# A change to a kernel

A Trainium2 kernel in raw Bass. Each change is traced through the code before it is run; then its result is given, and at the end why.

## The inputs

From the reference program:

~~~python
kernel_name = 'mk_vit_tower_postln_d4_tok_img768_r4_233254'
~~~

The reference program's inputs, by name, type and shape:

~~~text
x: float32 [32, 3, 84, 84]
L0_tok_offset_w: float32 [512, 3, 16, 16]
L0_tok_offset_b: float32 [512]
L0_tok_dconv_w: float32 [192, 3, 16, 16]
L0_tok_bn_gamma: float32 [192]
L0_tok_bn_beta: float32 [192]
L0_attn_Wq: float32 [192, 192]
L0_attn_Wkv: float32 [192, 192]
L0_attn_Wo_ctx: float32 [192, 192]
L0_attn_bo_ctx: float32 [192]
L0_attn_Wo_lat: float32 [192, 192]
L0_attn_bo_lat: float32 [192]
L0_attn_ln_g: float32 [16]
L0_attn_ln_b: float32 [16]
L0_ffn_Wg: float32 [192, 8]
L0_ffn_W1: float32 [8, 192, 1024]
L0_ffn_W2: float32 [8, 512, 192]
L1_attn_Wq: float32 [768, 192]
L1_attn_bq: float32 [768]
L1_attn_Wk: float32 [192, 192]
L1_attn_bk: float32 [192]
L1_attn_Wv: float32 [192, 192]
L1_attn_bv: float32 [192]
L1_attn_A: float32 [16, 16]
L1_attn_id_bias: float32 [48, 16]
L1_attn_sink_scalars: float32 [48, 1, 1]
L1_attn_v_nulls: float32 [4, 192]
L1_attn_Wo: float32 [4, 192, 192]
L1_attn_bo: float32 [4, 192]
L1_ffn_Wg: float32 [8, 192]
L1_ffn_bg: float32 [8]
L1_ffn_Wqkv: float32 [576, 192]
L1_ffn_bqkv: float32 [576]
L1_ffn_Wproj: float32 [192, 192]
L1_ffn_bproj: float32 [192]
L1_ffn_A: float32 [8, 16, 192]
L1_ffn_ba: float32 [8, 16]
L1_ffn_Bm: float32 [8, 576, 16]
L1_ffn_bb: float32 [8, 576]
L2_attn_qkv_w: float32 [576, 192]
L2_attn_proj_w: float32 [192, 192]
L2_attn_proj_b: float32 [192]
L2_ffn_gate_weight: float32 [16, 192]
L2_ffn_Wg: float32 [16, 768, 192]
L2_ffn_Wu: float32 [16, 768, 192]
L2_ffn_Wd: float32 [16, 192, 768]
L2_ffn_Ws_g: float32 [384, 192]
L2_ffn_Ws_u: float32 [384, 192]
L2_ffn_Ws_d: float32 [192, 384]
L3_attn_Wq: float32 [192, 192]
L3_attn_bq: float32 [192]
L3_attn_Wk: float32 [192, 192]
L3_attn_bk: float32 [192]
L3_attn_Wv: float32 [192, 192]
L3_attn_bv: float32 [192]
L3_attn_Wp: float32 [192, 192]
L3_attn_bp: float32 [192]
L3_ffn_W_qkv: float32 [576, 192]
L3_ffn_b_qkv: float32 [576]
L3_ffn_W_gate: float32 [8, 192]
L3_ffn_b_gate: float32 [8]
L3_ffn_A: float32 [8, 16, 192]
L3_ffn_B_lora: float32 [8, 576, 16]
L3_ffn_W_proj: float32 [192, 192]
L3_ffn_b_proj: float32 [192]
~~~

## The kernel

This version passes the check below. Parts that the changes do not touch are left out, as marked.

~~~python
from contextlib import ExitStack, contextmanager
import numpy as np
import concourse.bass as bass
from concourse import mybir
F32 = mybir.dt.float32
U32 = mybir.dt.uint32
TO_INTEGER = 1.5 * 2 ** 23
ALU = mybir.AluOpType
ACT = mybir.ActivationFunctionType
AX_X = mybir.AxisListType.X
IMAGES, TOKENS, DIM = 32, 25, 192
HEADS, HEAD_DIM = 12, 16
QUAD = 32
IMG_PER_TILE = 4
P = QUAD * IMG_PER_TILE
TILES = IMAGES // IMG_PER_TILE
HALVES = 2
HALF = DIM // HALVES
GROUPS = HEADS // 4
# ... lines 20 to 22 left out
class Tower:
# ... lines 24 to 37 left out
    def sb(self, name, shape):
        return self.scope.enter_context(self.nc.sbuf_tensor(self.prefix + name, shape, F32))
# ... lines 40 to 75 left out
def finish_norm(tw, name):
# ... lines 77 to 79 left out
    with nc.Block() as block:
# ... lines 81 to 90 left out
        def _(act):
            act.wait_ge(aggregated, TILES)
            nc.scalar.activation(tw.rstd[:], tw.mean_var[:, :, 1:2], ACT.Sqrt, bias=tw.eps[:]).then_inc(rooted, 1)
def rope_attention(tw, name, w, fetch):
    nc = tw.nc
    PAIRS = TILES // 2
    IMAGES_2 = 2 * IMG_PER_TILE
    PAIR_TOKENS = IMAGES_2 * TOKENS
# ... lines 99 to 101 left out
    FIRST_Q, FIRST_K, LAST = 0, 1, 2
    scale = HEAD_DIM ** -0.5
    half = P // 2
    folded, scaled_out, ones_ready = tw.sem(name + "_folded"), tw.sem(name + "_scaled_out"), tw.sem(name + "_ones")
    tokens_cleared, ends_cleared, probs_cleared, out_cleared = (tw.sem(name + x) for x in ("_tokens_cleared", "_ends_cleared", "_probs_cleared", "_out_cleared"))
    hT_in_psum, hT_ready = tw.sem(name + "_hT_in_psum"), tw.sem(name + "_hT_ready")
    in_psum, turned, rotated = ([tw.sem(f"{name}_{x}{b}") for b in range(3)] for x in ("in_psum", "turned", "rotated"))
    last_q_rotated, k_wide, k_ready = tw.sem(name + "_last_q_rotated"), tw.sem(name + "_k_wide"), tw.sem(name + "_k_ready")
    v_in_psum, v_squared, v_summed, v_logged, v_inverse, v_spread, v_ready = (tw.sem(name + x) for x in ("_v_in_psum", "_v_squared", "_v_summed", "_v_logged", "_v_inverse", "_v_spread", "_v_ready"))
    scores_in_psum, masked, row_max, shifted, probs_ready = (tw.sem(name + x) for x in ("_scores_in_psum", "_masked", "_row_max", "_shifted", "_probs"))
    pT_in_psum, pT_ready = tw.sem(name + "_pT_in_psum"), tw.sem(name + "_pT_ready")
    out_in_psum, inv_ready, out_ready = tw.sem(name + "_out_in_psum"), tw.sem(name + "_inv_ready"), tw.sem(name + "_out_ready")
    outT_in_psum, outT_ready = tw.sem(name + "_outT_in_psum"), tw.sem(name + "_outT_ready")
    y_in_psum, y_ready = tw.sem(name + "_y_in_psum"), tw.sem(name + "_y_ready")
    with ExitStack() as ctx:
        def sb(nm, shape):
            return ctx.enter_context(nc.sbuf_tensor(name + nm, shape, F32))
        def pb(nm, shape):
            return ctx.enter_context(nc.psum_tensor(name + nm, shape, F32))
        hT = sb("hT", [P, 2, HALVES, 2, P])
        parts = sb("parts", [P, 2, 3, 2, PAIR_TOKENS])
        kr = sb("kr", [P, 2, 2, IMAGES_2, QUAD])
        qT = sb("qT", [P, 2, 2, IMAGES_2, QUAD])
        kd = sb("kd", [P, 2, 2, IMAGES_2, 4, QUAD])
        v_square = sb("v_square", [P, IMG_PER_TILE * GROUPS * HEAD_DIM])
        v_rstd = sb("v_rstd", [P, 2, IMG_PER_TILE * GROUPS])
        v_rstd_wide = sb("v_rstd_wide", [P, 2, IMG_PER_TILE * GROUPS, 4])
        v_heads = sb("v_heads", [P, 4, IMG_PER_TILE, GROUPS, 4, HEAD_DIM + 1])
        probs = sb("probs", [P, 2, GROUPS, 4, QUAD])
        pT = sb("pT", [P, 2, GROUPS, P])
        top = sb("top", [P, 2, HEADS])
# ... lines 133 to 149 stand in the diff
        block.sync(fetch)
        @block.tensor
        def _(pe):
            def turn_tokens(t):
# ... lines 154 to 160 stand in the diff
            def project(f, b):
# ... lines 162 to 171 stand in the diff
                        mm = nc.tensor.matmul(bank_of[b][:, turn * PAIR_TOKENS:(turn + 1) * PAIR_TOKENS], w["qk"][:, k, b, turn, :], tokens,
                                              start=(k == 0), stop=(k == 1))
                mm.then_inc(in_psum[b], 1)
            def project_values(t):
# ... lines 176 to 188 stand in the diff
            def score(t):
                f, z = t // 2, t % 2
                pe.wait_ge(rotated[FIRST_Q], f + 1)
# ... lines 192 to 204 stand in the diff
                pe.wait_ge(probs_ready, t + 1)
                if t >= 2:
                    pe.wait_ge(outT_ready, t - 1)
                for g in range(GROUPS):
                    mm = nc.tensor.transpose(bank_t[:, g * P:(g + 1) * P], probs[:, t % 2, g].rearrange("p a n -> p (a n)"), tw.identity[:])
                mm.then_inc(pT_in_psum, 1)
            def mix_values(t):
                pe.wait_ge(pT_ready, t + 1)
# ... lines 213 to 218 stand in the diff
                        mm = nc.tensor.matmul(bank_o[at, g * WIDE:(g + 1) * WIDE], pT[:, t % 2, g, at], v_heads[:, t % 4, j, g, :, :], start=True, stop=True)
                mm.then_inc(out_in_psum, 1)
            def turn_out(t):
                pe.wait_ge(out_ready, t + 1)
                pe.wait_ge(pT_ready, min(t + 2, TILES))
                if t:
                    pe.wait_ge(outT_ready, t)
                for k in range(HALVES):
                    mm = nc.tensor.transpose(ps_outT[:, k * P:(k + 1) * P], out[:, t % 2, k * HALF:(k + 1) * HALF], tw.identity[:])
                mm.then_inc(outT_in_psum, 1)
            def project_out(t):
                pe.wait_ge(outT_ready, t + 1)
                pe.wait_ge(out_ready, min(t + 2, TILES))
                if t:
                    pe.wait_ge(y_ready, t)
                else:
                    pe.wait_ge(scaled_out, 2)
                for c in range(2):
                    for k in range(HALVES):
                        mm = nc.tensor.matmul(ps_y, outT[:, t % 2, c, k].rearrange("q j n -> q (j n)"), w["proj"][:, c, k, :],
                                              start=(c == 0 and k == 0), stop=(c == 1 and k == 1))
# ... lines 240 to 249 stand in the diff
                if 0 <= i < TILES:
                    score(i)
                if 1 <= i <= TILES:
# ... lines 253 to 269 stand in the diff
        def _(dve):
            nc.vector.memset(hT[HALF:P], 0.0).then_inc(tokens_cleared, 1)
            nc.vector.memset(qT[:, :, :, :, TOKENS:QUAD], 0.0)
            nc.vector.memset(kd[:, :, :, :, :, TOKENS:QUAD].rearrange("p z b i a n -> p (z b i a) n"), 0.0).then_inc(ends_cleared, 1)
            sums = v_heads[:, :, :, :, :, HEAD_DIM].rearrange("p t j g a -> p (t j g) a")
            nc.vector.tensor_copy(sums, w["row_head"][:].unsqueeze(1).to_broadcast([P, 4 * IMG_PER_TILE * GROUPS, 4]))
# ... lines 276 to 279 left out
            def turn(f, b):
                dve.wait_ge(in_psum[b], f + 1)
                if f >= 2:
                    dve.wait_ge(rotated[b], f - 1)
# ... lines 284 to 297 stand in the diff
                    dve.wait_ge(v_ready, t - 1)
                nc.vector.tensor_reduce(v_rstd[:, t % 2, :], v_square[:].rearrange("p (x d) -> p x d", d=HEAD_DIM), AX_X, ALU.add).then_inc(v_summed, 1)
            def store_values(t):
                dve.wait_ge(v_inverse, t + 1)
                columns = IMG_PER_TILE * GROUPS
                nc.vector.tensor_tensor(v_rstd_wide[:, t % 2], v_rstd[:, t % 2, :].unsqueeze(2).to_broadcast([P, columns, 4]),
                                        w["row_head"][:].unsqueeze(1).to_broadcast([P, columns, 4]), ALU.mult).then_inc(v_spread, 1)
                dve.wait_ge(v_spread, t + 1)
# ... lines 306 to 312 stand in the diff
                dve.wait_ge(probs_cleared, 1)
                by_group = top[:, t % 2].rearrange("p (g a) -> p g a", g=GROUPS)
                shape = [P, GROUPS, 4, TOKENS]
# ... lines 316 to 323 stand in the diff
            def divide(t):
                dve.wait_ge(out_in_psum, t + 1)
                nc.vector.reciprocal(inv_sum[:, t % 2].unsqueeze(2), ps_o[:, :, HEAD_DIM:HEAD_DIM + 1]).then_inc(inv_ready, 1)
                dve.wait_ge(inv_ready, t + 1)
                if t >= 2:
                    dve.wait_ge(outT_in_psum, t - 1)
                nc.vector.tensor_tensor(out[:, t % 2].rearrange("p (h d) -> p h d", d=HEAD_DIM), ps_o[:, :, 0:HEAD_DIM],
                                        inv_sum[:, t % 2].unsqueeze(2).to_broadcast([P, HEADS, HEAD_DIM]), ALU.mult).then_inc(out_ready, 1)
            def add_residual(t):
                dve.wait_ge(y_in_psum, t + 1)
# ... lines 334 to 363 stand in the diff
        def _(act):
            def store_tokens(t):
# ... lines 366 to 379 stand in the diff
                act.wait_ge(v_logged, t + 1)
                nc.scalar.activation(v_rstd[:, t % 2, :], v_rstd[:, t % 2, :], ACT.Exp, scale=-0.5).then_inc(v_inverse, 1)
            def exponent(t):
                act.wait_ge(shifted, t + 1)
                x = probs[:, t % 2, :, :, 0:TOKENS].rearrange("p g a n -> p (g a) n")
                nc.scalar.activation(x, x, ACT.Exp, scale=scale).then_inc(probs_ready, 1)
            def store_probs(t):
# ... lines 387 to 389 left out
                nc.scalar.copy(pT[:, t % 2].rearrange("p g n -> p (g n)"), bank_t[:, 0:GROUPS * P]).then_inc(pT_ready, 1)
# ... lines 391 to 401 left out
            for i in range(-2, TILES + 2):
                f, z = i // 2 + 1, i % 2
                if 0 <= i < TILES:
                    square_values(i)
# ... lines 406 to 413 stand in the diff
                    store_tokens(2 * f + 2 + z)
        @block.gpsimd
        def _(pool):
            nc.gpsimd.memset(outT[:], 0.0).then_inc(out_cleared, 1)
            nc.gpsimd.memset(probs[:, :, :, :, TOKENS:QUAD].rearrange("p z g a n -> p (z g a) n"), 0.0).then_inc(probs_cleared, 1)
            def add(rows, to, f, b):
                p = parts[rows, f % 2, b]
                return nc.gpsimd.tensor_tensor(to[rows, f % 2, b // 2, :, 0:TOKENS], by_image(p[:, 0, :]), by_image(p[:, 1, :]), ALU.add)
            everything, low, high = slice(0, P), slice(0, half), slice(half, P)
            for f in range(PAIRS):
# ... lines 424 to 445 stand in the diff
    PAIR_TOKENS = 2 * IMG_PER_TILE * TOKENS
    WIDE = 4 * (HEAD_DIM + 1)
    scale = HEAD_DIM ** -0.5
    adapted, unit = kind == "adapted", kind == "unit"
# ... lines 450 to 455 left out
    q_ready, k_first, k_scaled, k_ready, k_wide = (tw.sem(name + x) for x in ("_q_ready", "_k_first", "_k_scaled", "_k_ready", "_k_wide"))
    v_in_psum, v_act, v_dve = tw.sem(name + "_v_in_psum"), tw.sem(name + "_v_act"), tw.sem(name + "_v_dve")
    scores_in_psum, row_max, shifted, probs_ready = (tw.sem(name + x) for x in ("_scores_in_psum", "_row_max", "_shifted", "_probs"))
    pT_in_psum, pT_ready = tw.sem(name + "_pT_in_psum"), tw.sem(name + "_pT_ready")
    out_in_psum, inv_ready, out_ready = tw.sem(name + "_out_in_psum"), tw.sem(name + "_inv_ready"), tw.sem(name + "_out_ready")
    outT_in_psum, outT_ready = tw.sem(name + "_outT_in_psum"), tw.sem(name + "_outT_ready")
    y_in_psum, y_ready = tw.sem(name + "_y_in_psum"), tw.sem(name + "_y_ready")
    with ExitStack() as ctx:
        def sb(nm, shape):
            return ctx.enter_context(nc.sbuf_tensor(name + nm, shape, F32))
        def pb(nm, shape):
            return ctx.enter_context(nc.psum_tensor(name + nm, shape, F32))
# ... lines 468 to 477 left out
        qT = sb("qT", [P, 2, 2, 2 * IMG_PER_TILE, QUAD])
        kd = sb("kd", [P, 2, 2, 2 * IMG_PER_TILE, 4, TOKENS])
        v_heads = sb("v_heads", [P, 4, IMG_PER_TILE, GROUPS, 4, HEAD_DIM + 1])
# ... lines 481 to 486 left out
        bank_h, bank_a, bank_b = pb("bank_h", [P, 512]), pb("bank_a", [P, 512]), pb("bank_b", [P, 512])
        bank_s, bank_t, bank_o = pb("bank_s", [P, GROUPS, 512]), pb("bank_t", [P, 512]), pb("bank_o", [P, 512])
        ps_v = bank_h[:, 0:IMG_PER_TILE * GROUPS * (HEAD_DIM + 1)].rearrange("p (x d) -> p x d", d=HEAD_DIM + 1)
        ps_s = bank_s[:, :, 0:4 * TOKENS].rearrange("p g (a n) -> p g a n", n=TOKENS)
        ps_o = bank_o[:, 0:GROUPS * WIDE].rearrange("p (h d) -> p h d", d=HEAD_DIM + 1)
        ps_outT = bank_t[0:HALF, 0:HALVES * P]
        ps_y = bank_o[:, 0:DIM]
        half = P // 2
        ps_q = (bank_a[:, 0:PAIR_TOKENS], bank_a[0:half, PAIR_TOKENS:2 * PAIR_TOKENS])
        ps_k = (bank_b[:, 0:PAIR_TOKENS], bank_a[half:P, PAIR_TOKENS:2 * PAIR_TOKENS])
        ps_down = bank_b[:, PAIR_TOKENS:2 * PAIR_TOKENS]
# ... lines 498 to 502 left out
        def image_tokens(t, k, j):
            at = slice(QUAD * j, QUAD * (j + 1))
            return given.hT[0:ROWS[k], k, t, at] if adapted else hT[0:ROWS[k], t // 2 % 2, k, t % 2, at]
# ... lines 506 to 509 left out
        def _(pe):
            def turn_tokens(f):
                pe.wait_ge(normed, 2 * f + 2)
                if f:
                    pe.wait_ge(v_act, 2 * f)
                    pe.wait_ge(v_dve, 2 * f)
                for k in range(HALVES):
                    for z in range(2):
                        mm = nc.tensor.transpose(bank_h[0:HALF, (2 * k + z) * P:(2 * k + z + 1) * P], h[:, 2 * f + z, k * HALF:(k + 1) * HALF], tw.identity[:])
                mm.then_inc(hT_in_psum, 1)
# ... lines 520 to 526 left out
            def project(f, ps, at):
                for k in range(HALVES):
                    mm = nc.tensor.matmul(ps, w["qk"][0:ROWS[k], k, at:at + P], pair_tokens(f, k), start=(k == 0), stop=(k == 1 and not adapted))
                if adapted:
                    mm = nc.tensor.matmul(ps, w["up_qk"][:, at:at + P], mixT[:, f % 2, :, 0:TOKENS], start=False, stop=True)
                return mm
            def project_queries_keys(f):
# ... lines 534 to 541 left out
                project(f, bank_b[:, 0:PAIR_TOKENS], P).then_inc(b_in_psum, 1)
                if f:
                    pe.wait_ge(q_ready, f)
                    pe.wait_ge(k_ready, f)
                project(f, bank_a[:, 0:PAIR_TOKENS], 0)
                project(f, bank_a[:, PAIR_TOKENS:2 * PAIR_TOKENS], 2 * P).then_inc(a_in_psum, 1)
            def sum_squares(f):
# ... lines 549 to 551 left out
                for x in range(2):
                    nc.tensor.matmul(bank_h[:, x * PAIR_TOKENS:(x + 1) * PAIR_TOKENS], w["same_head"][:], square[:, f % 2, x, :], start=True, stop=True)
                nc.tensor.matmul(bank_b[:, PAIR_TOKENS:2 * PAIR_TOKENS], w["same_head"][:], square[:, f % 2, 2, :], start=True, stop=True).then_inc(sums_in_psum, 1)
            def project_values(t):
# ... lines 556 to 564 left out
                for j in range(IMG_PER_TILE):
                    for k in range(HALVES):
                        for a in range(4):
                            mm = nc.tensor.matmul(ps_v[QUAD * a:QUAD * (a + 1), GROUPS * j:GROUPS * (j + 1), :], image_tokens(t, k, j), w["v"][0:ROWS[k], k, a, :],
                                                  start=(k == 0), stop=(k == 1 and not adapted))
                    if adapted:
                        for a in range(4):
                            mm = nc.tensor.matmul(ps_v[QUAD * a:QUAD * (a + 1), GROUPS * j:GROUPS * (j + 1), :], mixT[:, t // 2 % 2, t % 2 * IMG_PER_TILE + j, :],
                                                  w["up_v"][:, a, :], start=False, stop=True)
                mm.then_inc(v_in_psum, 1)
            def score(t):
                f, z = t // 2, t % 2
                pe.wait_ge(q_ready, f + 1)
                pe.wait_ge(k_ready, f + 1)
# ... lines 579 to 582 left out
                for g in range(GROUPS):
                    rows = slice(half, P) if g == 1 else slice(0, half)
                    for j in range(IMG_PER_TILE):
                        mm = nc.tensor.matmul(bank_s[QUAD * j:QUAD * (j + 1), g, 0:4 * TOKENS], qT[rows, f % 2, g // 2, z * IMG_PER_TILE + j, :],
                                              kd[rows, f % 2, g // 2, z * IMG_PER_TILE + j, :, :], start=True, stop=True)
                mm.then_inc(scores_in_psum, 1)
# ... lines 589 to 595 left out
            def mix_values(t):
# ... lines 597 to 599 left out
                if t >= 2:
                    pe.wait_ge(y_ready, t - 1)
                for g in range(GROUPS):
                    for j in range(IMG_PER_TILE):
                        at = slice(QUAD * j, QUAD * (j + 1))
                        mm = nc.tensor.matmul(bank_o[at, g * WIDE:(g + 1) * WIDE], pT[:, t % 2, g, at], v_heads[:, t % 4, j, g, :, :], start=True, stop=True)
                mm.then_inc(out_in_psum, 1)
            def turn_out(t):
                pe.wait_ge(out_ready, t + 1)
# ... lines 609 to 614 left out
            def project_out(t):
                pe.wait_ge(outT_ready, t + 1)
                pe.wait_ge(out_ready, min(t + 2, TILES))
                if t:
                    pe.wait_ge(y_ready, t)
                nc.tensor.matmul(ps_y, outT[:, t % 2, 0, :], w["proj"][0:HALF + 1, 0, :], start=True, stop=False)
                nc.tensor.matmul(ps_y, outT[0:HALF, t % 2, 1, :], w["proj"][0:HALF, 1, :], start=False, stop=True).then_inc(y_in_psum, 1)
# ... lines 622 to 625 left out
            for i in range(-2, TILES + 2):
                f, z = i // 2 + 1, i % 2
                ahead = f < PAIRS
# ... lines 629 to 647 left out
        def _(dve):
# ... lines 649 to 654 left out
            if unit:
# ... lines 656 to 660 left out
                nc.vector.tensor_tensor(by_head, by_head, mean[:].unsqueeze(2).to_broadcast([HALF, HALVES * 2 * HEADS, HEAD_DIM]), ALU.subtract).then_inc(centred, 1)
            nc.vector.memset(outT[HALF:HALF + 1, :, 0], 1.0).then_inc(ones_ready, 1)
            def mix_adapters(f):
                dve.wait_ge(down_in_psum, f + 1)
                dve.wait_ge(cleared, 4)
                if f >= 2:
                    dve.wait_ge(v_in_psum, 2 * f - 2)
# ... lines 668 to 674 left out
            def store_keys(f):
                if f >= 2:
                    dve.wait_ge(scores_in_psum, 2 * f - 2)
                    if unit:
                        dve.wait_ge(k_wide, f - 1)
                if unit:
                    dve.wait_ge(inverse, 2 * f + 2)
                    nc.vector.tensor_tensor(k_unit[:, f % 2, 0], ps_k[0], inv_std[:, f % 2, 1], ALU.mult).then_inc(k_first, 1)
                    nc.vector.tensor_tensor(k_unit[half:P, f % 2, 1], ps_k[1], inv_std[half:P, f % 2, 2], ALU.mult).then_inc(k_scaled, 1)
                    nc.vector.tensor_tensor(qT[:, f % 2, 0, :, 0:TOKENS], by_image(ps_q[0]), by_image(inv_std[:, f % 2, 0]), ALU.mult)
                    nc.vector.tensor_tensor(qT[0:half, f % 2, 1, :, 0:TOKENS], by_image(ps_q[1]), by_image(inv_std[0:half, f % 2, 2]), ALU.mult).then_inc(q_ready, 1)
                    dve.wait_ge(k_scaled, f + 1)
                    diagonal(slice(half, P), f, 1, k_unit[half:P, f % 2, 1]).then_inc(k_ready, 1)
                else:
# ... lines 689 to 691 left out
                    diagonal(slice(half, P), f, 1, ps_k[1]).then_inc(k_ready, 1)
            def store_values(t):
                dve.wait_ge(v_in_psum, t + 1)
# ... lines 695 to 701 left out
            def shift(t):
                dve.wait_ge(scores_in_psum, t + 1)
                dve.wait_ge(cleared, 4)
                by_group = top[:, t % 2].rearrange("p (g a) -> p g a", g=GROUPS)
                nc.vector.tensor_reduce(by_group, ps_s, AX_X, ALU.max).then_inc(row_max, 1)
# ... lines 707 to 711 left out
            def divide(t):
                dve.wait_ge(out_in_psum, t + 1)
                nc.vector.reciprocal(inv_sum[:, t % 2].unsqueeze(2), ps_o[:, :, HEAD_DIM:HEAD_DIM + 1]).then_inc(inv_ready, 1)
# ... lines 715 to 717 left out
                nc.vector.tensor_tensor(out[:, t % 2].rearrange("p (h d) -> p h d", d=HEAD_DIM), ps_o[:, :, 0:HEAD_DIM],
                                        inv_sum[:, t % 2].unsqueeze(2).to_broadcast([P, HEADS, HEAD_DIM]), ALU.mult).then_inc(out_ready, 1)
            def add_residual(t):
                dve.wait_ge(y_in_psum, t + 1)
                nc.vector.tensor_tensor(tw.y[:, t, :], ps_y, residual(t), ALU.add).then_inc(y_ready, 1)
# ... lines 723 to 726 left out
            for i in range(-2, TILES + 2):
                f, z = i // 2 + 1, i % 2
                ahead = f < PAIRS
# ... lines 730 to 746 left out
        def _(act):
# ... lines 748 to 808 left out
            for i in range(-2, TILES + 2):
                f, z = i // 2 + 1, i % 2
                ahead = f < PAIRS
# ... lines 812 to 844 left out
BRANCHES = 4
ALL_HEADS = BRANCHES * HEADS
def branch_attention(tw, name, w):
    nc = tw.nc
    PAIRS = TILES // 2
    UNITS = BRANCHES * GROUPS
    PREP = ALL_HEADS * HEAD_DIM // P
    ITEMS = IMG_PER_TILE * GROUPS
    QUERIES = BRANCHES * TOKENS
    ROW = HALF + 1
    PAIR_TOKENS = 2 * IMG_PER_TILE * TOKENS
# ... lines 856 to 861 left out
    k_in_psum, k_turned, k_ready = tw.sem(name + "_k_in_psum"), tw.sem(name + "_k_turned"), tw.sem(name + "_k_ready")
    k_squared, k_summed, k_var, k_rstd, k_scaled = (tw.sem(name + x) for x in ("_k_squared", "_k_summed", "_k_var", "_k_rstd", "_k_scaled"))
    kT_in_psum, kT_ready = tw.sem(name + "_kT_in_psum"), tw.sem(name + "_kT_ready")
    v_in_psum, v_act, v_dve = tw.sem(name + "_v_in_psum"), tw.sem(name + "_v_act"), tw.sem(name + "_v_dve")
    q_in_psum, q_ready = tw.sem(name + "_q_in_psum"), tw.sem(name + "_q_ready")
    scores_in_psum, masked, magnitude, exped = (tw.sem(name + x) for x in ("_scores_in_psum", "_masked", "_magnitude", "_exped"))
    logged, softened, gated = tw.sem(name + "_logged"), tw.sem(name + "_softened"), tw.sem(name + "_gated")
    out_in_psum, inv_ready, out_ready = tw.sem(name + "_out_in_psum"), tw.sem(name + "_inv_ready"), tw.sem(name + "_out_ready")
    outT_in_psum, outT_ready = tw.sem(name + "_outT_in_psum"), tw.sem(name + "_outT_ready")
    y_in_psum, y_ready = tw.sem(name + "_y_in_psum"), tw.sem(name + "_y_ready")
    with ExitStack() as ctx:
        def sb(nm, shape):
            return ctx.enter_context(nc.sbuf_tensor(name + nm, shape, F32))
        def pb(nm, shape):
            return ctx.enter_context(nc.psum_tensor(name + nm, shape, F32))
# ... lines 877 to 889 left out
        qT = sb("qT", [P, 2, GROUPS, BRANCHES, PAIR_TOKENS])
        v_heads = sb("v_heads", [P, 4, IMG_PER_TILE, GROUPS, 4, HEAD_DIM + 1])
# ... lines 892 to 896 left out
        bank_s = pb("bank_s", [P, 3, 512])
        bank_q = pb("bank_q", [P, 512])
        bank_h = pb("bank_h", [P, 512])
        bank_k = pb("bank_k", [P, 512])
        bank_o = pb("bank_o", [P, 2, 512])
        ps_hT = bank_h[0:HALF, :]
        ps_v = bank_h[:, 0:ITEMS * (HEAD_DIM + 1)].rearrange("p (x d) -> p x d", d=HEAD_DIM + 1)
        ps_k = bank_k[:, 0:2 * DIM].rearrange("p (z h d) -> p z h d", z=2, d=HEAD_DIM)
        ps_kT = bank_k[:, 0:GROUPS * P].rearrange("p (x n) -> p x n", n=QUAD)
        ps_y = bank_o[:, 0, 0:DIM]
        OUT_COLS = 4 * (HEAD_DIM + 1)
# ... lines 908 to 917 left out
        def _(pe):
            def turn_tokens(f):
                pe.wait_ge(normed, 2 * f + 2)
                if f:
                    pe.wait_ge(v_act, 2 * f)
                    pe.wait_ge(v_dve, 2 * f)
                for k in range(HALVES):
                    for z in range(2):
                        mm = nc.tensor.transpose(ps_hT[:, (2 * k + z) * P:(2 * k + z + 1) * P], h[:, (2 * f + z) % 6, k * HALF:(k + 1) * HALF], tw.identity[:])
                mm.then_inc(hT_in_psum, 1)
# ... lines 928 to 949 left out
            def project_queries(f, u):
                g, half = u // 2, u % 2
# ... lines 952 to 969 left out
            def score(t):
# ... lines 971 to 975 left out
                for j in range(IMG_PER_TILE):
                    for g in range(GROUPS):
                        x = j * GROUPS + g
                        at = (z * IMG_PER_TILE + j) * TOKENS
# ... lines 980 to 984 left out
            def mix_values(t):
# ... lines 986 to 991 left out
                for j in range(IMG_PER_TILE):
                    for g in range(GROUPS):
                        at = (j % 2 * GROUPS + g) * OUT_COLS
# ... lines 995 to 997 left out
            def turn_out(t):
                pe.wait_ge(out_ready, t + 1)
                for j in range(IMG_PER_TILE):
                    for k in range(HALVES):
                        turned = bank_o[0:HALF, j // 2, k * 2 * QUERIES:(k + 1) * 2 * QUERIES].rearrange("q (c i n) -> q c i n", c=BRANCHES, i=2)
# ... lines 1003 to 1021 left out
            for b in range(-1, PAIRS):
                f, s, t = b + 1, 2 * b, 2 * b + 2
                back, ahead = b >= 0, f < PAIRS
# ... lines 1025 to 1061 left out
        def _(dve):
# ... lines 1063 to 1105 left out
            def turn_queries(f, u):
                g, half = u // 2, u % 2
# ... lines 1108 to 1129 left out
            def mask(t):
# ... lines 1131 to 1152 left out
            for b in range(-1, PAIRS):
                f, s, t = b + 1, 2 * b, 2 * b + 2
                back, ahead = b >= 0, f < PAIRS
# ... lines 1156 to 1194 left out
        def _(act):
# ... lines 1196 to 1241 left out
            for b in range(-1, PAIRS):
                f, s, t = b + 1, 2 * b, 2 * b + 2
                back, ahead = b >= 0, f < PAIRS
# ... lines 1245 to 1262 left out
        def _(pool):
# ... lines 1264 to 1269 left out
            def scale_keys(t):
                z, half = t % 2, HEAD_DIM // 2
# ... lines 1272 to 1283 left out
GRID = 5
TILE_TOKENS = IMG_PER_TILE * TOKENS
KPOINTS = PATCH * PATCH
KHALVES = KPOINTS // P
CHANNELS = 3
IMAGE = 84
MARGIN = 2
WINDOW = PATCH + 2 * MARGIN
HALF_COLS = PATCH // KHALVES
WINDOW_X = HALF_COLS + 2 * MARGIN
# ... lines 1294 to 1301 left out
PER_BANK = 512 // (IMG_PER_TILE * CHANNELS * WINDOW_X)
def offsets(tw, k, w, load_rest):
# ... lines 1304 to 1316 left out
    with tw.scratch(), nc.psum_tensor("ps_conv", [P, 2, 512], F32) as ps_conv, nc.psum_tensor("ps_turn", [P, 2, 512], F32) as ps_turn:
# ... lines 1318 to 1320 left out
        with nc.Block() as block:
# ... lines 1322 to 1330 left out
            def _(pe):
# ... lines 1332 to 1337 left out
                def turn(t, p):
                    pe.wait_ge(s["pos"], n(t))
                    pe.wait_ge(s["posT"], n(t) - 2)
                    for h in range(KHALVES):
                        mm = nc.tensor.transpose(ps_turn[:, p, h * TILE_TOKENS:(h + 1) * TILE_TOKENS], pos[:, p, 1, h * P:(h + 1) * P],
                                                 tw.identity[0:TILE_TOKENS, 0:TILE_TOKENS])
                    mm.then_inc(s["turned"], 1)
# ... lines 1345 to 1395 left out
def sample(tw, k, w):
# ... lines 1397 to 1428 left out
    with tw.scratch():
# ... lines 1430 to 1436 left out
        with nc.psum_tensor("ps_rows", [P, 2, 4, 512], F32) as ps, nc.Block() as block:
# ... lines 1438 to 1544 left out
def any_far(tw, k):
    nc = tw.nc
    reduced, compared, joined, turned, done = (tw.sem("far_" + x) for x in ("reduced", "compared", "joined", "turned", "done"))
# ... lines 1548 to 1550 left out
    with nc.psum_tensor("ps_far", [1, 512], F32) as ps, nc.Block() as block:
# ... lines 1552 to 1568 left out
def project_and_norm(tw, k, w, load_late):
# ... lines 1570 to 1573 left out
    with tw.scratch(), ExitStack() as ctx:
        ps = ctx.enter_context(nc.psum_tensor("ps_tok", [HALF, HALVES, 2, 512], F32))
        ps_y = ctx.enter_context(nc.psum_tensor("ps_tok_y", [P, 2, 512], F32))
# ... lines 1577 to 1627 left out
                    nc.vector.tensor_copy(tw.y[:, t, :], ps_y[:, t % 2, 0:DIM]).then_inc(s["y_ready"], 1)
# ... lines 1629 to 1653 left out
def front(tw, m, name, wg, experts, pair=True, fetch=None):
    nc = tw.nc
    s = {k: tw.sem("front_" + k) for k in "normed hT_in_psum hT_ready gated logits_ready".split()}
    with nc.psum_tensor(name + "ps_hT", [HALF, 2, 512], F32) as ps_hT, \
            nc.psum_tensor(name + "ps_gate", [P, 512], F32) as ps_gate, nc.Block() as block:
# ... lines 1659 to 1677 left out
            def turn(t):
                pe.wait_ge(s["normed"], t + 1)
                if t >= 2:
                    pe.wait_ge(s["hT_ready"], t - 1)
                for k in range(HALVES):
                    mm = nc.tensor.transpose(ps_hT[:, t % 2, k * P:(k + 1) * P], m.h[:, t, k * HALF:(k + 1) * HALF], tw.identity[:])
                mm.then_inc(s["hT_in_psum"], 1)
# ... lines 1685 to 1729 left out
    shape = [P, TILES, 8]
# ... lines 1731 to 1742 left out
    shape = [P, TILES, 8]
# ... lines 1744 to 1763 left out
def spread_gate(tw, m, name, biased):
    nc = tw.nc
    expanded, turned = tw.sem(name + "_expanded"), tw.sem(name + "_turned")
    RANK = P // 8
    with nc.sbuf_tensor(name + "_wide", [P, TILES, 8, RANK], F32) as wide, nc.psum_tensor(name + "_ps_spread", [P, 2, 512], F32) as ps, \
# ... lines 1769 to 1805 left out
    turned, picked, ranked = tw.sem(name + "_turned"), tw.sem(name + "_picked"), tw.sem(name + "_ranked")
# ... lines 1807 to 1864 left out
        def pb(nm):
            return ctx.enter_context(nc.psum_tensor(name + nm, [P, 2, 512], F32))
        x = lists.x
        ranks = sb("ranks", [P, 2, 2, IMAGES * TOKENS])
        count, shift = sb("count", [C, 8, 2]), sb("shift", [C, 8, 2])
# ... lines 1870 to 1928 left out
            def turn(e):
                pe.wait_ge(gathered[e], 32)
                if e >= 2:
                    pe.wait_ge(s["xT_ready"], e - 1)
                for h in range(HALVES):
                    for k in range(2):
                        mm = nc.tensor.transpose(ps_x[:, e % 2, h, k * C:(k + 1) * C], x[0:C, e, k, h * HALF:(h + 1) * HALF], tw.identity[0:C, 0:C])
                mm.then_inc(s["x_in_psum"], 1)
# ... lines 1937 to 2058 left out
        self.row, self.shift = tw.sb("choice_row", [16, self.slots]), tw.sb("choice_shift", [16, self.slots])
# ... lines 2060 to 2077 left out
        def pb(nm):
            return ctx.enter_context(nc.psum_tensor(name + nm, [P, 2, 512], F32))
# ... lines 2080 to 2089 left out
        rows = choice.y_rows.rearrange("(t p) n -> p t n", p=P)
# ... lines 2091 to 2125 left out
            def turn(e):
                pe.wait_ge(gathered[e], 16)
                if e >= 2:
                    pe.wait_ge(s["xT_ready"], e - 1)
                for k in range(HALVES):
                    mm = nc.tensor.transpose(ps_x[:, e % 2, k, :], x[:, e, k * HALF:(k + 1) * HALF], tw.identity[0:C, 0:C])
                mm.then_inc(s["x_in_psum"], 1)
# ... lines 2133 to 2312 left out
        def weight(nm, src, shape, group=late):
# ... lines 2314 to 2393 left out
        rows = PADDED_ROWS
# ... lines 2395 to 2477 left out
    rows = padded.transpose(0, 2, 1, 3).reshape(TILES, IMG_PER_TILE, PADDED, CHANNELS, PADDED)
# ... lines 2479 to 2483 left out
    at = lambda i, size: slice(MARGIN + size * i, MARGIN + size * (i + 1))
# ... lines 2485 to 2495 left out
    column, half = np.arange(WINDOW_X), np.arange(KHALVES)
# ... lines 2497 to 2516 left out
    blocked = np.where((np.arange(QUAD) < context)[:, None] & (token >= context)[None], -1e30, 0.0).astype(np.float32)
# ... lines 2518 to 2520 left out
    def with_bias(weight, bias, extra=None):
# ... lines 2522 to 2555 left out
        at = slice(TOKENS, TOKENS + BRANCHES)
# ... lines 2557 to 2561 left out
    half = HEAD_DIM // 2
# ... lines 2563 to 2591 left out
    row = np.arange(P)
# ... lines 2593 to 2614 left out
~~~

## The check

Each version is built for the chip and then run in the instruction-level simulator with its race detector on. The run must end, and the outputs must be finite and agree with the reference within bounds. A version can fail by a data race, a semaphore race, a deadlock, NaN or inf, wrong values, a read of memory that it has not written, or a refusal by the build. The simulator fills memory that was never written with NaN and refuses most reads of bytes that still belong to an earlier tile. The race detector takes semaphore waits and drains, with what follows from them, as order. Queue order serves between TensorE's matmuls and transposes, except in the row-tile case below; on another engine it does not order a compute instruction's write after an earlier compute instruction's read, whatever the distance. It also counts as data races, when nothing orders them, two engines on one PSUM bank and 32-partition quadrant, reads included; two matmuls from different row tiles of one tiling mode into one bank and quadrant; and two Pool instructions in which different Q7 cores both read or both write the same 16 partitions, the cores being counted from each operand's start partition. A wait on an engine's compute instruction covers its earlier compute instructions. Most reads of SBUF or PSUM bytes last written under another tensor's name are refused, padding included.

## Change 1, to the kernel above

~~~diff
--- before.py
+++ after.py
@@ -133,17 +133,21 @@
         inv_sum = sb("inv_sum", [P, 2, HEADS])
         out = sb("out", [P, 2, DIM])
         outT = sb("outT", [P, 2, 2, HALVES, IMG_PER_TILE, QUAD])
-        bank_h, bank_a, bank_b = pb("bank_h", [P, 512]), pb("bank_a", [P, 512]), pb("bank_b", [P, 512])
-        bank_s, bank_t, bank_o = pb("bank_s", [P, GROUPS, 512]), pb("bank_t", [P, 512]), pb("bank_o", [P, 512])
+        bank_v = [pb("bank_v0", [P, 512]), pb("bank_v1", [P, 512])]
+        bank_a, bank_b = pb("bank_a", [P, 512]), pb("bank_b", [P, 512])
+        bank_s, bank_t, bank_o = pb("bank_s", [P, 2, 512]), pb("bank_t", [P, 512]), pb("bank_o", [P, 512])
         v_cols = IMG_PER_TILE * GROUPS * HEAD_DIM
-        ps_v = bank_h[:, 0:v_cols].rearrange("p (x d) -> p x d", d=HEAD_DIM)
+        ps_v = [bank[:, 0:v_cols].rearrange("p (x d) -> p x d", d=HEAD_DIM) for bank in bank_v]
         ps_hT = bank_a[0:HALF, 0:2 * P]
-        ps_s = bank_s[:, :, 0:4 * TOKENS].rearrange("p g (a n) -> p g a n", n=TOKENS)
+        group_cols = 4 * TOKENS
+        score_at = [(0, 0), (1, 0), (0, group_cols)]
+        ps_even = bank_s[:, 0, 0:2 * group_cols].rearrange("p (g a n) -> p g a n", g=2, n=TOKENS)
+        ps_odd = bank_s[:, 1:2, 0:group_cols].rearrange("p g (a n) -> p g a n", n=TOKENS)
         ps_o = bank_o[:, 0:GROUPS * WIDE].rearrange("p (h d) -> p h d", d=HEAD_DIM + 1)
         ps_outT = bank_t[0:HALF, 0:HALVES * P]
         ps_y = bank_o[:, 0:DIM]
-        ps_bias = bank_s[HALF:HALF + 1, 0, 0:2 * DIM]
-        bank_of = {FIRST_Q: bank_a, FIRST_K: bank_b, LAST: bank_b}
+        ps_bias = bank_o[HALF:HALF + 1, 0:2 * DIM]
+        bank_of = {FIRST_K: bank_b, LAST: bank_a, FIRST_Q: bank_b}
         def by_image(x):
             return x.rearrange("p (i n) -> p i n", n=TOKENS)
         block = ctx.enter_context(nc.Block())
@@ -154,7 +158,7 @@
                 if t:
                     pe.wait_ge(hT_ready, t)
                 if t >= 2:
-                    pe.wait_ge(turned[FIRST_Q], t // 2)
+                    pe.wait_ge(turned[LAST], t // 2)
                 for k in range(HALVES):
                     mm = nc.tensor.transpose(ps_hT[:, k * P:(k + 1) * P], tw.y[:, t, k * HALF:(k + 1) * HALF], tw.identity[:])
                 mm.then_inc(hT_in_psum, 1)
@@ -162,10 +166,10 @@
                 pe.wait_ge(hT_ready, 2 * f + 2)
                 if not f:
                     pe.wait_ge(tokens_cleared, 1)
-                if b == LAST:
+                if b == FIRST_Q:
                     pe.wait_ge(turned[FIRST_K], f + 1)
                 elif f:
-                    pe.wait_ge(turned[FIRST_Q if b == FIRST_Q else LAST], f)
+                    pe.wait_ge(turned[FIRST_Q if b == FIRST_K else LAST], f)
                 for turn in range(2):
                     for k in range(HALVES):
                         tokens = hT[:, f % 2, k].rearrange("q z (j n) -> q (z j) n", n=QUAD)[:, :, 0:TOKENS]
@@ -176,13 +180,13 @@
                 f, z = t // 2, t % 2
                 pe.wait_ge(k_wide, f + 1)
                 pe.wait_ge(k_ready, f + 1)
-                if t:
-                    pe.wait_ge(v_ready, t)
+                if t >= 2:
+                    pe.wait_ge(v_ready, t - 1)
                 else:
                     pe.wait_ge(ends_cleared, 1)
                 for j in range(IMG_PER_TILE):
                     first, last = (kd[:, f % 2, block, z * IMG_PER_TILE + j].rearrange("q a n -> q (a n)") for block in range(2))
-                    to = ps_v[:, GROUPS * j:GROUPS * (j + 1), :].rearrange("n g d -> n (g d)")
+                    to = ps_v[t % 2][:, GROUPS * j:GROUPS * (j + 1), :].rearrange("n g d -> n (g d)")
                     nc.tensor.matmul(to[:, 0:2 * HEAD_DIM], first, w["centre"][:, 0:2 * HEAD_DIM], start=True, stop=True)
                     mm = nc.tensor.matmul(to[:, 2 * HEAD_DIM:], last[0:half], w["centre"][0:half, 0:HEAD_DIM], start=True, stop=True)
                 mm.then_inc(v_in_psum, 1)
@@ -192,13 +196,12 @@
                 pe.wait_ge(k_wide, f + 1)
                 pe.wait_ge(k_ready, f + 1)
                 if t:
-                    pe.wait_ge(masked, t)
-                else:
-                    pe.wait_ge(folded, 2)
+                    pe.wait_ge(masked, 2 * t)
                 for g in range(GROUPS):
                     rows = slice(half, P) if g == 1 else slice(0, half)
+                    bank, at = score_at[g]
                     for j in range(IMG_PER_TILE):
-                        mm = nc.tensor.matmul(bank_s[QUAD * j:QUAD * (j + 1), g, 0:4 * TOKENS], qT[rows, f % 2, g // 2, z * IMG_PER_TILE + j, :],
+                        mm = nc.tensor.matmul(bank_s[QUAD * j:QUAD * (j + 1), bank, at:at + group_cols], qT[rows, f % 2, g // 2, z * IMG_PER_TILE + j, :],
                                               kd[rows, f % 2, g // 2, z * IMG_PER_TILE + j, :, 0:TOKENS], start=True, stop=True)
                 mm.then_inc(scores_in_psum, 1)
             def turn_probs(t):
@@ -213,6 +216,8 @@
                 pe.wait_ge(v_ready, t + 1)
                 if t >= 2:
                     pe.wait_ge(y_ready, t - 1)
+                elif not t:
+                    pe.wait_ge(folded, 2)
                 for g in range(GROUPS):
                     for j in range(IMG_PER_TILE):
                         at = slice(QUAD * j, QUAD * (j + 1))
@@ -240,10 +245,6 @@
                 mm.then_inc(y_in_psum, 1)
             turn_tokens(0)
             turn_tokens(1)
-            for c in range(2):
-                for k in range(HALVES):
-                    mm = nc.tensor.matmul(ps_bias[:, c * DIM:(c + 1) * DIM], w["shift"][:], w["proj"][0:HALF, c, k, :], start=(k == 0), stop=(k == 1))
-            mm.then_inc(folded, 1)
             for i in range(-2, TILES + 2):
                 f, z = i // 2 + 1, i % 2
                 ahead = f < PAIRS
@@ -253,17 +254,22 @@
                     turn_probs(i - 1)
                 if ahead and z == 0:
                     project(f, FIRST_K)
-                    project(f, FIRST_Q)
+                    project(f, LAST)
                 if 1 <= i <= TILES:
                     mix_values(i - 1)
+                if ahead and z == 0:
+                    project(f, FIRST_Q)
                 if i >= 2:
                     turn_out(i - 2)
-                if ahead and z == 0:
-                    project(f, LAST)
+                if i == -2:
+                    for c in range(2):
+                        for k in range(HALVES):
+                            mm = nc.tensor.matmul(ps_bias[:, c * DIM:(c + 1) * DIM], w["shift"][:], w["proj"][0:HALF, c, k, :], start=(k == 0), stop=(k == 1))
+                    mm.then_inc(folded, 1)
+                if f + 1 < PAIRS:
+                    turn_tokens(2 * f + 2 + z)
                 if 0 <= i + 1 < TILES:
                     project_values(i + 1)
-                if f + 1 < PAIRS:
-                    turn_tokens(2 * f + 2 + z)
                 if i >= 2:
                     project_out(i - 2)
         @block.vector
@@ -284,14 +290,6 @@
                 pair = lambda x: x.rearrange("p (s i n) -> p s i n", s=2, n=TOKENS)
                 nc.vector.tensor_tensor(pair(parts[:, f % 2, b].rearrange("p s n -> p (s n)")), pair(bank_of[b][:, 0:2 * PAIR_TOKENS]),
                                         w["cos_sin"][:].unsqueeze(2).to_broadcast([P, 2, IMAGES_2, TOKENS]), ALU.mult).then_inc(turned[b], 1)
-            def spread_last_keys(f):
-                dve.wait_ge(rotated[LAST], f + 1)
-                if f >= 2:
-                    dve.wait_ge(scores_in_psum, 2 * f - 2)
-                    dve.wait_ge(v_in_psum, 2 * f - 2)
-                shape = [half, IMAGES_2, 4, TOKENS]
-                nc.vector.tensor_tensor(kd[0:half, f % 2, 1, :, :, 0:TOKENS], kr[half:P, f % 2, 1, :, 0:TOKENS].unsqueeze(2).to_broadcast(shape),
-                                        w["head_mask"][half:P, :].unsqueeze(1).unsqueeze(3).to_broadcast(shape), ALU.mult).then_inc(k_ready, 1)
             def sum_values(t):
                 dve.wait_ge(v_squared, t + 1)
                 if t >= 2:
@@ -306,7 +304,7 @@
                 if t >= 4:
                     dve.wait_ge(out_in_psum, t - 3)
                 shape = [P, columns, 4, HEAD_DIM]
-                nc.vector.tensor_tensor(v_heads[:, t % 4, :, :, :, 0:HEAD_DIM].rearrange("p j g a d -> p (j g) a d"), ps_v.unsqueeze(2).to_broadcast(shape),
+                nc.vector.tensor_tensor(v_heads[:, t % 4, :, :, :, 0:HEAD_DIM].rearrange("p j g a d -> p (j g) a d"), ps_v[t % 2].unsqueeze(2).to_broadcast(shape),
                                         v_rstd_wide[:, t % 2].unsqueeze(3).to_broadcast(shape), ALU.mult).then_inc(v_ready, 1)
             def shift(t):
                 dve.wait_ge(scores_in_psum, t + 1)
@@ -316,8 +314,10 @@
                 if t >= 2:
                     dve.wait_ge(pT_in_psum, t - 1)
                 x = probs[:, t % 2, :, :, 0:TOKENS]
-                nc.vector.tensor_tensor(x, ps_s, w["mask"][:].unsqueeze(1).unsqueeze(1).to_broadcast(shape), ALU.add).then_inc(masked, 1)
-                dve.wait_ge(masked, t + 1)
+                blocked = w["mask"][:].unsqueeze(1).unsqueeze(1)
+                nc.vector.tensor_tensor(x[:, 0:GROUPS:2], ps_even, blocked.to_broadcast([P, 2, 4, TOKENS]), ALU.add).then_inc(masked, 1)
+                nc.vector.tensor_tensor(x[:, 1:2], ps_odd, blocked.to_broadcast([P, 1, 4, TOKENS]), ALU.add).then_inc(masked, 1)
+                dve.wait_ge(masked, 2 * t + 2)
                 nc.vector.tensor_reduce(by_group, x, AX_X, ALU.max).then_inc(row_max, 1)
                 dve.wait_ge(row_max, t + 1)
                 nc.vector.tensor_tensor(x, x, by_group.unsqueeze(3).to_broadcast(shape), ALU.subtract).then_inc(shifted, 1)
@@ -334,30 +334,29 @@
                 nc.vector.tensor_tensor(tw.y[:, t, :], ps_y, tw.y[:, t, :], ALU.add).then_inc(y_ready, 1)
                 dve.wait_ge(y_ready, t + 1)
                 nc.vector.bn_stats(tw.moments[:, t, :], tw.y[:, t, :])
+            def fold_norm():
+                dve.wait_ge(folded, 1)
+                bias = w["proj"][HALF:HALF + 1, :, 0, :]
+                nc.vector.tensor_tensor(bias, bias, ps_bias.rearrange("q (c n) -> q c n", c=2), ALU.add).then_inc(folded, 1)
+                rows = w["proj"][0:HALF].rearrange("q c k n -> q (c k n)")
+                nc.vector.tensor_scalar(rows, rows, w["gain"][:], None, ALU.mult).then_inc(scaled_out, 2)
             for i in range(-2, TILES + 2):
                 f, z = i // 2 + 1, i % 2
                 ahead = f < PAIRS
                 if 0 <= i < TILES:
+                    sum_values(i)
                     shift(i)
-                if 0 <= i < TILES:
-                    sum_values(i)
+                if ahead and z == 0:
+                    turn(f, FIRST_K)
+                    turn(f, LAST)
                 if 1 <= i <= TILES:
                     divide(i - 1)
                 if ahead and z == 0:
-                    turn(f, FIRST_K)
                     turn(f, FIRST_Q)
-                if ahead and z == 1:
-                    spread_last_keys(f)
-                if i == -1:
-                    dve.wait_ge(folded, 1)
-                    bias = w["proj"][HALF:HALF + 1, :, 0, :]
-                    nc.vector.tensor_tensor(bias, bias, ps_bias.rearrange("q (c n) -> q c n", c=2), ALU.add).then_inc(folded, 1)
-                    rows = w["proj"][0:HALF].rearrange("q c k n -> q (c k n)")
-                    nc.vector.tensor_scalar(rows, rows, w["gain"][:], None, ALU.mult).then_inc(scaled_out, 2)
                 if 0 <= i < TILES:
                     store_values(i)
-                if ahead and z == 0:
-                    turn(f, LAST)
+                if i == -1:
+                    fold_norm()
                 if i >= 2:
                     add_residual(i - 2)
         @block.scalar
@@ -366,14 +365,13 @@
                 act.wait_ge(hT_in_psum, t + 1)
                 f, z = t // 2, t % 2
                 if f >= 2:
-                    act.wait_ge(in_psum[LAST], f - 1)
                     act.wait_ge(in_psum[FIRST_Q], f - 1)
                 nc.scalar.copy(hT[0:HALF, f % 2, :, z, :], ps_hT.rearrange("q (k n) -> q k n", n=P)).then_inc(hT_ready, 1)
             def square_values(t):
                 act.wait_ge(v_in_psum, t + 1)
                 if t:
                     act.wait_ge(v_summed, t)
-                nc.scalar.activation(v_square[:], bank_h[:, 0:v_cols], ACT.Square).then_inc(v_squared, 1)
+                nc.scalar.activation(v_square[:], bank_v[t % 2][:, 0:v_cols], ACT.Square).then_inc(v_squared, 1)
             def invert_values(t):
                 act.wait_ge(v_summed, t + 1)
                 nc.scalar.activation(v_rstd[:, t % 2, :], v_rstd[:, t % 2, :], ACT.Ln, scale=1.0 / HEAD_DIM, bias=tw.eps[:]).then_inc(v_logged, 1)
@@ -406,8 +404,8 @@
                 if 1 <= i <= TILES:
                     store_probs(i - 1)
                 if 0 <= i < TILES:
+                    invert_values(i)
                     exponent(i)
-                    invert_values(i)
                 if i >= 2:
                     store_out(i - 2)
                 if f + 1 < PAIRS:
@@ -424,22 +422,25 @@
                 pool.wait_ge(turned[FIRST_K], f + 1)
                 if f >= 2:
                     pool.wait_ge(scores_in_psum, 2 * f - 2)
-                    pool.wait_ge(k_ready, f - 1)
+                    pool.wait_ge(v_in_psum, 2 * f - 2)
                 add(everything, kr, f, FIRST_K).then_inc(rotated[FIRST_K], 1)
-                pool.wait_ge(turned[FIRST_Q], f + 1)
+                pool.wait_ge(turned[LAST], f + 1)
                 pool.wait_ge(rotated[FIRST_K], f + 1)
-                add(everything, qT, f, FIRST_Q).then_inc(rotated[FIRST_Q], 1)
+                add(high, kr, f, LAST).then_inc(rotated[LAST], 1)
+                pool.wait_ge(rotated[LAST], f + 1)
+                shape = [half, IMAGES_2, 4, TOKENS]
+                nc.gpsimd.tensor_tensor(kd[0:half, f % 2, 1, :, :, 0:TOKENS], kr[half:P, f % 2, 1, :, 0:TOKENS].unsqueeze(2).to_broadcast(shape),
+                                        w["head_mask"][half:P, :].unsqueeze(1).unsqueeze(3).to_broadcast(shape), ALU.mult).then_inc(k_ready, 1)
+                pool.wait_ge(k_ready, f + 1)
                 shape = [P, IMAGES_2, 4, TOKENS]
-                if f >= 2:
-                    pool.wait_ge(v_in_psum, 2 * f - 2)
                 nc.gpsimd.tensor_tensor(kd[:, f % 2, 0, :, :, 0:TOKENS], kr[:, f % 2, 0, :, 0:TOKENS].unsqueeze(2).to_broadcast(shape),
                                         w["head_mask"][:].unsqueeze(1).unsqueeze(3).to_broadcast(shape), ALU.mult).then_inc(k_wide, 1)
-                pool.wait_ge(turned[LAST], f + 1)
                 pool.wait_ge(k_wide, f + 1)
                 add(low, qT, f, LAST).then_inc(last_q_rotated, 1)
                 pool.wait_ge(last_q_rotated, f + 1)
-                add(high, kr, f, LAST).then_inc(rotated[LAST], 1)
-                pool.wait_ge(rotated[LAST], f + 1)
+                pool.wait_ge(turned[FIRST_Q], f + 1)
+                add(everything, qT, f, FIRST_Q).then_inc(rotated[FIRST_Q], 1)
+                pool.wait_ge(rotated[FIRST_Q], f + 1)
 def attention(tw, name, kind, w, given=None):
     nc = tw.nc
     PAIRS = TILES // 2
~~~

### Trace

1. The hunks, in diff order.
 - Allocation: `bank_h` becomes `bank_v[0..1]`; `bank_s` shrinks to two banks; `score_at`, `ps_even` and `ps_odd` are new; `ps_bias` moves to `bank_o`; `bank_of` puts LAST in `bank_a` and both FIRST_K and FIRST_Q in `bank_b`.
 - PE waits: `turn_tokens` waits `turned[LAST]`; the `project` waits are permuted; `project_values` uses `ps_v[t % 2]` and `v_ready, t - 1`.
 - PE scores: `score` waits `masked, 2 * t`; `mix_values(0)` waits `folded, 2`.
 - PE loop: the projection order is K, LAST, Q; the bias matmuls move to i = -2; `turn_tokens` precedes `project_values`.
 - DVE: `spread_last_keys` is removed, the mask add is split in two, `fold_norm` is a function, and the order changes.
 - ACT: one wait is dropped, `bank_v` is read, and `invert_values` precedes `exponent`.
 - Pool: it takes over the last-keys spread, in a new order.

2. PSUM space. The banks are v0, v1, a, b, s (2), t and o, which is 8, the number the Trainium skill gives per partition.

3. Score layout. Group 0 goes to bank 0 columns 0:100, group 1 to bank 1 columns 0:100, group 2 to bank 0 columns 100:200. Do different row tiles meet in one bank? `rows` is 64:128 only for g == 1, so bank 0 takes only row tile 0 and bank 1 only row tile 64. Each matmul has `start=True, stop=True`, so group 2 clearing the bits in bank 0 harms no open sum. `ps_even` reads 200 columns as [P,2,4,25], in the order group 0, group 2. `x[:, 0:GROUPS:2]` selects groups 0 and 2. `ps_odd` is [P,1,4,25] against `x[:, 1:2]`. Shapes and meaning agree, and each instruction has one PSUM input.

4. `masked` now rises by 2 per tile, both on DVE. `shift(0)` waits 2, `shift(3)` waits 8. `score(1)` waits 2 and `score(7)` waits 14: exactly the reads of the previous tile. No other printed wait in `rope_attention` names `masked`.

5. `bank_v`. Tile t reuses the bank of t-2. `v_ready, t - 1` means `store_values(t-2)` has ended, and it had waited on `v_inverse`, after ACT's Square. Both readers are covered. Tiles 0 and 1 take fresh banks and wait `ends_cleared`. ACT at t+1 and DVE at t read different banks.

6. `bank_a` holds `ps_hT` and LAST. `turn_tokens(2)` and `(3)` wait `turned[LAST]` >= 1, and `(6)` waits 3, the read at f=2. `project(f, LAST)` waits `hT_ready, 2f + 2`, so ACT's copies are over. In `bank_b`, Q(f) waits `turned[FIRST_K], f + 1` and K(f) waits `turned[FIRST_Q], f`. No bank conflict.

7. `hT` reuse. ACT waits only `in_psum[FIRST_Q], f - 1`. On PE, FIRST_Q is now the last of the three projections, and the skill's PSUM and TensorE pages state that matmuls complete in program order. The dropped LAST wait is implied.

8. Pool chain for one f: add K, wait; add LAST high into `kr`, wait; spread to `kd[0:64]`, wait `k_ready`; wide, wait `k_wide`; add LAST low, wait; add Q, wait. The spread reads partitions 64:128 with cores 0-3 and writes 0:64. Do different cores collide with neighbours? Each pair of instructions has a semaphore wait between them, including the final `rotated[FIRST_Q]` before the next f. Both inputs start at 64, all operands are in SBUF, and the pattern is the 4-D form of the wide spread.

9. `kd` reuse at f=2: Pool waits `scores_in_psum` 2 and `v_in_psum` 2, so tiles 0 and 1 have been read. `kr` is now read only by Pool, so the old `k_ready, f - 1` wait is not needed. Tails come from the DVE memsets, closed by `ends_cleared`, and the data bytes are disjoint.

10. `parts` for LAST. Previously `rotated[LAST]` came after the low add. Now it comes before it, and `turn(f, LAST)` waits only `rotated[LAST], f - 1`. Can DVE overwrite `parts[0:64, f % 2, LAST]` while Pool's low add of f-2 still reads it? At f=2 DVE is at i=2, and `shift(2)` precedes the turn. It waits `scores_in_psum` 3; `score(2)` had waited `rotated[FIRST_Q]` 2, which Pool issued after waiting `last_q_rotated` for f=0 and f=1. At f=3, i=4, `score(4)` needs 3. The read is ordered transitively for every f.

11. Does `score` see the low queries? It waits `rotated[FIRST_Q]`, and Pool waited `last_q_rotated` before that add. Yes.

12. Bias. PE writes `bank_o` row 96 at i=-2, DVE reads it in `fold_norm` at i=-1 after `folded` 1, and `mix_values(0)` at i=1 waits `folded` 2. `project_out(0)` still waits `scaled_out`. Row 96 is a quadrant start. PE's `score` loses its own folded wait, but `bank_s` no longer holds the bias.

13. Deadlock, start. i=-2: PE projects K and LAST, then Q after `turned[FIRST_K]` 1, which DVE gives first. Then come the bias and `turn_tokens(2)`, needing `turned[LAST]` 1, given by DVE's second turn. i=-1: `turn_tokens(3)` needs `hT_ready` 3 from ACT's i=-2 work. `project_values(0)` needs `k_ready` and `k_wide` 1; Pool needs only turned K and LAST. This runs.

14. Deadlock, middle, i=2, f=2. PE: `score(2)` needs `rotated[FIRST_Q]` 2, from the turns at i=0. K and LAST are projected, then `mix_values(1)` needs `v_ready` 2, stored by DVE at i=1. DVE: `sum_values(2)`, `shift(2)`, turns K and LAST, `divide(1)` after the mix, turn Q. ACT inverts 2 after the sum. `turn_tokens(6)` waits `turned[LAST]` 3, which DVE reaches without PE's later work. i=3: `project_values(4)` needs Pool f=2, which needs scores 2 and values 2, both past. At the end (i=8, 9) no projections remain, and mixing, output turning and residuals keep their order.

15. Same-engine DVE hazards after reordering. `v_rstd` and `v_rstd_wide` at t are written after `sum_values` waited `v_ready, t - 1`. `top` is written after `pT_in_psum, t - 1`, which follows the shifted read of t-2. `v_square` on ACT waits `v_summed`. `fold_norm` reads its operands after `folded` 1, so PE's reads of `w["proj"]` are over.

16. Weighing. No fault follows from the printed lines. The riskiest access is DVE's rewrite of the LAST slot of `parts`, closed by `shift` through `pe.wait_ge(rotated[FIRST_Q], f + 1)`. Some doubt stays with the builder's handling of the stepped slice and the partition-shifting Pool operation. The forecast is a pass.

Verdict before the run: it passes the check (chance of passing: 86 in 100).

### Result

The version passed the check. It also gave the right result on a Trainium2 chip.

## Why change 1 passed

A near version failed with a data race:

~~~text
PsumBankConflict: PSUM bank conflict (core 0): PE WRITE(L0_attnbank_s) and the earlier PE WRITE(L0_attnbank_s) both use PSUM bank 4, partitions 0-31, and nothing orders them: the earlier instruction is PE instruction #538 and engine PE is only synchronized with PE instructions through #527. PSUM collision: two Tensor Engine matmuls from different row tiles (stationary operands at SBUF partitions 0 and 64, tiling mode 64x32) write the same PSUM bank quadrant (partitions 0-31 and 0-31) without ordering. The PE array runs different row tiles of one tiling mode concurrently; on trn2 this is NRT error 1004 (PSUM_COLLISION) at 4 or more fp32 columns per matmul and silently wrong sums at 1-2 column [cut]
~~~

From that version to this one (the hunks that bear on the fault; 3 others are left out):

~~~diff
--- before.py
+++ after.py
@@ -136,14 +136,16 @@
         bank_v = [pb("bank_v0", [P, 512]), pb("bank_v1", [P, 512])]
         bank_a, bank_b = pb("bank_a", [P, 512]), pb("bank_b", [P, 512])
-        bank_s, bank_t, bank_o, bank_y = pb("bank_s", [P, 512]), pb("bank_t", [P, 512]), pb("bank_o", [P, 512]), pb("bank_y", [P, 512])
+        bank_s, bank_t, bank_o = pb("bank_s", [P, 2, 512]), pb("bank_t", [P, 512]), pb("bank_o", [P, 512])
         v_cols = IMG_PER_TILE * GROUPS * HEAD_DIM
         ps_v = [bank[:, 0:v_cols].rearrange("p (x d) -> p x d", d=HEAD_DIM) for bank in bank_v]
         ps_hT = bank_a[0:HALF, 0:2 * P]
         group_cols = 4 * TOKENS
-        ps_s = bank_s[:, 0:GROUPS * group_cols].rearrange("p (g a n) -> p g a n", g=GROUPS, n=TOKENS)
+        score_at = [(0, 0), (1, 0), (0, group_cols)]
+        ps_even = bank_s[:, 0, 0:2 * group_cols].rearrange("p (g a n) -> p g a n", g=2, n=TOKENS)
+        ps_odd = bank_s[:, 1:2, 0:group_cols].rearrange("p g (a n) -> p g a n", n=TOKENS)
         ps_o = bank_o[:, 0:GROUPS * WIDE].rearrange("p (h d) -> p h d", d=HEAD_DIM + 1)
         ps_outT = bank_t[0:HALF, 0:HALVES * P]
-        ps_y = bank_y[:, 0:DIM]
-        ps_bias = bank_y[HALF:HALF + 1, 0:2 * DIM]
+        ps_y = bank_o[:, 0:DIM]
+        ps_bias = bank_o[HALF:HALF + 1, 0:2 * DIM]
         bank_of = {FIRST_K: bank_b, LAST: bank_a, FIRST_Q: bank_b}
         def by_image(x):
@@ -195,9 +197,10 @@
                 pe.wait_ge(k_ready, f + 1)
                 if t:
-                    pe.wait_ge(masked, t)
+                    pe.wait_ge(masked, 2 * t)
                 for g in range(GROUPS):
                     rows = slice(half, P) if g == 1 else slice(0, half)
+                    bank, at = score_at[g]
                     for j in range(IMG_PER_TILE):
-                        mm = nc.tensor.matmul(bank_s[QUAD * j:QUAD * (j + 1), g * group_cols:(g + 1) * group_cols], qT[rows, f % 2, g // 2, z * IMG_PER_TILE + j, :],
+                        mm = nc.tensor.matmul(bank_s[QUAD * j:QUAD * (j + 1), bank, at:at + group_cols], qT[rows, f % 2, g // 2, z * IMG_PER_TILE + j, :],
                                               kd[rows, f % 2, g // 2, z * IMG_PER_TILE + j, :, 0:TOKENS], start=True, stop=True)
                 mm.then_inc(scores_in_psum, 1)
~~~

The easiest break is in `score`. Its `rows` give group 1 a stationary operand at partitions 64 to 127 and groups 0 and 2 one at 0 to 63, with no wait between the groups. `score_at = [(0, 0), (1, 0), (0, group_cols)]` puts group 1 alone in the second bank of `bank_s`, while groups 0 and 2 share the first. Each bank therefore sees one row tile only.

The near version had `bank_s` as `pb("bank_s", [P, 512])` and wrote `g * group_cols:(g + 1) * group_cols`, so all three groups landed in one bank. Its message reports exactly that: two PE writes to `L0_attnbank_s`, bank 4, partitions 0-31, stationary operands at 0 and 64. The columns were disjoint, which did not help. By the partitions 0 and 64 the pair is group 0 or 2 against group 1.

The deciding rule, in the message and in the Trainium skill's PSUM page, is that different row tiles of one tiling mode may not write one bank and quadrant unordered. The near version also filled eight banks, with `bank_y` as the eighth. This one moves `ps_y` and `ps_bias` into `bank_o` to pay for the second score bank.

The trace in hindsight. The forecast was right. Step 3 decided it: it asked whether row tiles meet in one bank and closed that with the placement of the three groups. The bank total of 8, the `masked` values 2, 8, 2 and 14, and the waits at f=2 and i=2 recount correctly. Step 16 ranks the LAST slot of `parts` as riskiest; step 10 closes it soundly, but the near run failed at the place of step 3. The pass settles the doubts of step 16 about the build and values for `x[:, 0:GROUPS:2]` and the partition-shifting Pool instruction; the correct result on the chip supports both there too. Step 14 also rests on unchanged ACT code that is partly left out, `store_out` and the waits of `store_probs`; the pass confirms that no deadlock comes from there.

To carry over. When matmul outputs are repacked into fewer PSUM banks, list for each bank and quadrant the start partition of every stationary operand written there without a wait between; disjoint columns do not separate different row tiles.
